# A change to a kernel

A Trainium2 kernel in raw Bass. Each change is traced through the code before it is run; then its result is given, and at the end why.

## The inputs

The reference program's inputs, by name, type and shape:

~~~text
L0_attn_a_x: float32 [4, 512, 256]
L0_attn_a_log_decay: float32 [16]
L0_attn_a_Wq: float32 [256, 256]
L0_attn_a_Wk: float32 [256, 256]
L0_attn_a_Wv: float32 [256, 256]
L0_attn_a_Wo: float32 [256, 256]
L0_attn_a_Wg1: float32 [256, 16]
L0_attn_a_Wg2: float32 [16, 256]
L0_attn_a_norm_w: float32 [256]
L0_attn_b_Wq: float32 [256, 256]
L0_attn_b_Wk: float32 [256, 64]
L0_attn_b_Wv: float32 [256, 64]
L0_attn_b_Wout: float32 [256, 256]
L0_ffn_gate_weight: float32 [32, 256]
L0_ffn_gate_up_proj: float32 [32, 192, 256]
L0_ffn_down_proj: float32 [32, 256, 96]
~~~

## The kernel

This version passes the check below. Parts that the changes do not touch are left out, as marked.

~~~python
from contextlib import ExitStack, contextmanager
import concourse.bass as bass
import numpy as np
from concourse import mybir
F32 = mybir.dt.float32
F32R = mybir.dt.float32r
I32 = mybir.dt.int32
U32 = mybir.dt.uint32
ALU = mybir.AluOpType
ACT = mybir.ActivationFunctionType
AX = mybir.AxisListType
P = 128
B, N, D = 4, 512, 256
TT = N // P
NT = B * TT
KD = D // P
H, HD = 16, 16
KV = 4
G = H // KV
PAD = 32
# ... lines 21 to 33 stand in the diff
AREA = 4 * TT * H * HD + TT * QKV + 3 * 4 * TT * KV * HD
PASSES = (("hi", "hi"), ("hi", "lo"), ("lo", "hi"))
@contextmanager
def signals(nc):
    given = []
    def sem(name):
        given.append(nc.alloc_semaphore(name))
        return given[-1]
    yield sem
    nc.clear_and_free_semaphores(given)
    nc.all_engine_barrier()
class Area:
    def __init__(self, nc, ctx, name, columns):
        ctx.enter_context(nc.sbuf_tensor(name, [P, columns], F32))
        self.nc, self.name, self.end = nc, name, nc.sbuf_base
        self.start = self.end - 4 * columns
class Placer:
    def __init__(self, area, use):
        self.area, self.use, self.at = area, use, area.start
# ... lines 53 to 58 left out
def loaded_parts(nc, ctx, name, shape):
    hi = ctx.enter_context(nc.sbuf_tensor(f"{name}_hi", shape, F32R))
    area = Area(nc, ctx, f"{name}_area", int(np.prod(shape[1:])))
    return Parts(hi, Placer(area, name).take("lo", shape, F32R)), Placer(area, name).take("raw", shape, F32)
class Steps:
    def __init__(self, eng, sem, base=0):
        self.eng, self.sem, self.base, self.n = eng, sem, base, 0
# ... lines 66 to 68 left out
    def settle(self):
        self.eng.wait_ge(self.sem, self.base + self.n)
class Parts:
    def __init__(self, hi, lo):
        self.hi, self.lo = hi, lo
# ... lines 74 to 76 left out
    pairs = [(s, m, sp, mp) for s, m in zip(stationary, moving) for sp, mp in PASSES]
    for i, (s, m, sp, mp) in enumerate(pairs):
        last = nc.tensor.matmul(out, s.hi if sp == "hi" else s.lo, m.hi if mp == "hi" else m.lo,
                                start=start and i == 0, stop=stop and i == len(pairs) - 1,
                                skip_group_check=True)
    return last
def lightning(nc, X, ident, ps, d, routing, xs_dram, tables_loaded, first_loads, x_loaded):
    HH = H // KD
    QUADS = H // 4
    UNITS = QUADS * TT
    HT2 = TT // 2
    W = HT2 * P
    STEPS_AHEAD = UNITS // 2
    DRAIN = 11
    FINAL = 2 * QUADS + 2
    BY_ACT = 40
    with ExitStack() as ctx:
        signal = ctx.enter_context(signals(nc))
        def sb(n, shape, dt=F32):
            return ctx.enter_context(nc.sbuf_tensor(f"a_{n}", shape, dt))
        def sem(n):
            return signal(f"a_{n}")
# ... lines 99 to 112 left out
        left = sb("left", [P, 1])
# ... lines 114 to 120 left out
        xn = sb("xn", [P, HT2, D])
        xt = parts("xt", [P, KD, W])
        q_t = sb("q_t", [P, KD, N])
        k_t = sb("k_t", [P, KD, N])
# ... lines 125 to 143 left out
        norm = Norm(nc, sb, signal, "a_ln", xn, HT2)
# ... lines 145 to 161 left out
        y_ready, y_added = sem("y_ready"), sem("y_added")
        bank_front, banks_route, bank_y, bank_turned = 0, [ps[:, 1, :]] * 4, 2, 3
# ... lines 164 to 170 left out
        block = ctx.enter_context(nc.Block())
# ... lines 172 to 175 left out
        def first(b):
            return isinstance(b, int) and b == 0
# ... lines 178 to 187 left out
        def scatters_at(unit):
            for f in range(B - 1):
                at = 2 * (unit - (f + 1) * UNITS - FINAL - routing.PLACED)
                if 0 <= at < routing.ALL:
                    yield f, at
                    yield f, at + 1
# ... lines 194 to 214 left out
        def _(sp):
            first_loads(sp, 0)
            sp.dma_start(ident[:, :], d["ident"]).then_inc(ident_loaded, 16)
            for _, raw, src in early:
                sp.dma_start(raw[:, :, :], src.rearrange("p (k n) -> p k n", k=KD)).then_inc(early_loaded, 16)
            for dst, src in consts:
                sp.dma_start(dst[:, :], src).then_inc(const_loaded, 16)
            for _, raw, src in late:
                sp.dma_start(raw[:, :, :], src.rearrange("p (k n) -> p k n", k=KD)).then_inc(late_loaded, 16)
            first_loads(sp, 1)
# ... lines 225 to 400 left out
            def finish(n, q, b):
                c = TT * b + n
                if q == 0 and exists(c - 1):
                    act.wait_ge(o_ready, c)
                    if some(c - 2):
                        act.wait_ge(o_turned, c - 2)
                    nc.scalar.copy(o_t[:, (n - 1) % 2, :], ps[:, bank_o, :]).then_inc(o_sb, 1)
                if q == 3 and exists(c - 2):
                    act.wait_ge(og_turned, c - 1)
                    if some(c - 2):
                        act.wait_ge(y_ready, c - 2)
                    nc.scalar.copy(og_t.hi[:, :, :],
                                   ps[:, bank_y, 0:D].rearrange("p (k n) -> p k n", k=KD)).then_inc(og_hi, 1)
# ... lines 414 to 468 left out
            def finish(n, q, b):
                c = TT * b + n
                if q in (0, 1) and exists(c - 2):
                    heads = slice(q * HH, (q + 1) * HH)
                    pool.wait_ge(ms_ready, c - 1)
                    if some(c - 2):
                        pool.wait_ge(scaled, c - 2)
                    nc.gpsimd.tensor_tensor(rrms[:, heads], ms[:, heads], root[:, heads],
                                            ALU.pow).then_inc(rrms_ready, 1)
                if q == 2 and exists(c - 1):
                    pool.wait_ge(og_ready, c)
                    if some(c - 1):
                        pool.wait_ge(ss_ready, c - 1)
                    nc.gpsimd.tensor_tensor(sq[:, :], og[:, (n - 1) % 2, :], og[:, (n - 1) % 2, :],
                                            ALU.mult).then_inc(sq_ready, 1)
# ... lines 484 to 645 left out
class Norm:
    def __init__(self, nc, take, signal, name, xn, tiles=TT):
        def sb(n, shape):
            return take(f"{name}_{n}", shape, F32)
        def sem(n):
            return signal(f"{name}_{n}")
        self.nc, self.xn, self.tiles = nc, xn, tiles
        self.steps = 2 * tiles + 1
# ... lines 654 to 694 left out
    def high(self, eng, f, k, xt, bank):
        eng.wait_ge(self.turned, KD * f + k + 1)
        self.nc.scalar.copy(xt.hi[:, k, :], bank[:, 0:self.tiles * P]).then_inc(self.hi_ready, 1)
    def low(self, eng, f, k, xt, bank):
        eng.wait_ge(self.hi_ready, KD * f + k + 1)
        self.nc.vector.tensor_tensor(xt.lo[:, k, :], bank[:, 0:self.tiles * P], xt.hi[:, k, :].bitcast(F32),
                                     ALU.subtract).then_inc(self.lo_ready, 1)
    def wait_low(self, eng, f, k):
        eng.wait_ge(self.lo_ready, KD * f + k + 1)
class Tables:
    def __init__(self, nc, sb):
        self.upper = sb("upper", [P, P])
        self.ones = sb("ones", [P, P])
        self.w_r = sb("w_r", [P, KD, E])
        self.pad_rows = sb("pad_rows", [P, ROW])
        self.iota = sb("iota", [P, 1])
        self.shift = sb("shift", [P, 1])
        self.dummy = sb("dummy_row", [P, 1])
        self.first = sb("first", [P, E])
        self.expert = sb("expert", [P, CLASSES * E])
        self.first_row = sb("first_row", [P, E])
# ... lines 716 to 721 stand in the diff
    RINGS = 2
    ALL = TT * TOPK
    def __init__(self, nc, take, signal, name, X, ident, tables, rows, xt, tab, pads, index):
        def sb(n, shape, dt=F32):
            return take(f"{name}_{n}", shape, dt)
        def sem(n):
            return signal(f"{name}_{n}")
        self.nc, self.X, self.ident, self.tables = nc, X, ident, tables
        self.rows, self.xt, self.tab, self.pads, self.index = rows, xt, tab, pads, index
# ... lines 731 to 746 left out
        self.ones8 = sb("ones8", [P, CLASSES * E])
        self.cum = sb("cum", [P, TT, TOPK])
# ... lines 749 to 754 left out
        self.rmass = sb("rmass", [P, TT])
        self.rest = sb("rest", [P, TT, E + TOPK])
        self.found = sb("found", [P, TT, E])
# ... lines 758 to 768 stand in the diff
        self.bound = sb("bound", [P, CLASSES, E])
# ... lines 770 to 779 left out
        self.row = sb("row", [P, 1])
# ... lines 781 to 788 left out
        self.scattered = [sem(f"scattered{f}") for f in range(B)]
# ... lines 790 to 801 left out
    def x_rows(self, f):
        return self.rows[:, f % self.RINGS, :, :]
# ... lines 804 to 808 left out
    def scatter(self, pool, f, k, xs):
        t, r = k // TOPK, k % TOPK
        if k == 0:
            pool.wait_ge(self.index_ready, f + 1)
        self.nc.gpsimd.indirect_dma_start(
            xs, bass.IndirectOffsetOnAxis(self.index[:, f, t, r:r + 1].bitcast(U32), 0),
            self.x_rows(f)[:, t, :], None, bounds_check=STORED - 1, oob_is_err=True).then_inc(self.scattered[f], 16)
    def tensor(self, pe, step, f, banks):
        nc, ps = self.nc, banks
# ... lines 818 to 854 left out
    def vector(self, dve, step, f, banks):
        nc, tables = self.nc, self.tables
        steps = Steps(dve, self.vec)
        steps.n = self.vec_n
        def each(v, n):
            return v[:, :, None].broadcast_to([P, TT, n])
# ... lines 861 to 896 left out
        if step == 8:
# ... lines 898 to 912 left out
            nc.vector.tensor_reduce(self.total[:, :], self.best[:, :, :], AX.X,
                                    ALU.add).then_inc(self.chosen_ready, 1)
        if step == 9:
# ... lines 916 to 919 left out
            steps.settle()
# ... lines 921 to 926 stand in the diff
            steps.settle()
            steps(nc.vector.tensor_scalar(self.active[:, :, 1:TOPK], self.cum[:, :, 0:TOPK - 1], KEEP, None,
# ... lines 929 to 934 stand in the diff
            steps(nc.vector.tensor_reduce(self.mass[:, :], self.kept[:, :, :], AX.X, ALU.add))
            steps(nc.vector.tensor_tensor(self.key[:, :, :], self.kept[:, :, :], self.inactive[:, :, :], ALU.add))
# ... lines 937 to 941 left out
            steps(nc.vector.reciprocal(self.rmass[:, :], self.mass_c[:, :]))
# ... lines 943 to 952 stand in the diff
                                  banks[3][:, TT * E:(TT + 2) * E].rearrange("p (c e) -> p c e", e=E)
# ... lines 954 to 958 left out
            nc.vector.tensor_scalar(self.index[:, f, :, :], self.placed8[:, :, :], -1.0, None,
                                    ALU.add).then_inc(self.index_ready, 1)
# ... lines 961 to 963 left out
        for n, (after, tiles) in enumerate(PHASES):
# ... lines 965 to 973 left out
    def count_tiles(self, dve, f):
        nc, tables = self.nc, self.tables
        steps = Steps(dve, self.lst)
        steps.n = self.lst_n
# ... lines 978 to 988 left out
    def list_tiles(self, dve, step, n, tiles):
        nc, tables = self.nc, self.tables
        steps = Steps(dve, self.lst)
        steps.n = self.lst_n
        final = n == len(PHASES) - 1
        Q = (1, 2, CLASSES)[n]
# ... lines 995 to 997 left out
        def each(v, q=Q):
            return v[:, None, :].broadcast_to([P, q, E])
# ... lines 1000 to 1022 left out
        if step == 14:
# ... lines 1024 to 1052 left out
            steps(nc.vector.tensor_copy(self.tab[:, n, 0:1], self.eid[:, :]))
            nc.vector.tensor_tensor(self.tab[:, n, 1:2], self.row[:, :], tables.dummy[:, :], ALU.add).then_inc(self.listed, 1)
# ... lines 1055 to 1077 stand in the diff
            self.nc.vector.tensor_tensor(parts[:, 0:left, :], parts[:, 0:left, :], parts[:, left:2 * left, :],
# ... lines 1079 to 1094 stand in the diff
            return ctx.enter_context(nc.sbuf_tensor(f"{name}_{n}", shape, dt))
        def sem(n):
            return signal(f"{name}_{n}")
        xs = sb("xs", [P, RING, 2, ROW])
        xts = sb("xts", [P, 2, 2 * KD * P])
# ... lines 1100 to 1122 stand in the diff
                routing.wait_tiles(eng, n)
            return nc.values_load(routing.tab[at:at + 1, n, 0:1], engines=[engine], min_val=0, max_val=E - 1,
                                  skip_runtime_bounds_check_because="the tile list is clipped to the experts")
        @block.sync
        def _(sp):
            def load(i):
                u, j = i // 2, i % 2
                n, at = place(i)
                if at == 0:
                    routing.wait_tiles(sp, n)
                    for f in range(PHASES[n][0] + 1):
                        sp.wait_ge(routing.scattered[f], 16 * routing.ALL)
                    if n == LAST:
                        sp.wait_ge(pads_stored, 16 * E)
                if j == 0 and u >= RING:
                    sp.wait_ge(y_ready, u - RING + 1)
                row = nc.values_load(routing.tab[at:at + 1, n, 1:2], engines=[mybir.EngineType.SP], min_val=0,
# ... lines 1140 to 1151 stand in the diff
                for e in range(first, first + count):
                    row = nc.values_load(routing.pads[0:1, e:e + 1], engines=[mybir.EngineType.SP], min_val=0,
                                         max_val=DUMMY - P,
# ... lines 1155 to 1170 stand in the diff
                pe.wait_ge(loaded[u % RING], 32 * (u // RING + 1))
                if u >= 2:
# ... lines 1173 to 1179 left out
            def gate_up(u):
                experts_of = [expert_of(pe, mybir.EngineType.PE, 2 * u + j) for j in range(2)]
# ... lines 1182 to 1248 left out
        def _(dve):
            def gated(u):
# ... lines 1251 to 1256 left out
                nc.vector.tensor_tensor(h[:, u % 2, :, 0:INTER], up, gate[:, u % 2, :, :],
                                        ALU.mult).then_inc(h_ready, 1)
            def weigh(u):
# ... lines 1260 to 1274 stand in the diff
                    gated(u - 1)
# ... lines 1276 to 1282 stand in the diff
                for step, f in steps_at(u):
# ... lines 1284 to 1294 stand in the diff
    UNITS = KV * GROUP
    ROT = D + KV * HD
    HEADS = H + KV
    LAG = 2
    RING = LAG + 1
    LATE = 6
    with ExitStack() as ctx:
        signal = ctx.enter_context(signals(nc))
        def sb(n, shape, dt=F32):
            return ctx.enter_context(nc.sbuf_tensor(f"b_{n}", shape, dt))
        def sem(n):
            return signal(f"b_{n}")
# ... lines 1307 to 1311 left out
        ahead = Placer(area, "b")
        xt = Parts(sb("xt_hi", [P, KD, N], F32R), sb("xt_lo", [P, KD, N], F32R))
# ... lines 1314 to 1337 stand in the diff
        q_hi, k_hi, q_stacked, k_stacked = sem("q_hi"), sem("k_hi"), sem("q_stacked"), sem("k_stacked")
        q_turned, k_turned, q_parts, k_parts = sem("q_turned"), sem("k_turned"), sem("q_parts"), sem("k_parts")
# ... lines 1340 to 1344 left out
        y_ready, y_added = sem("y_ready"), sem("y_added")
        w_loaded, w_hi_done, w_lo_done = sem("w_loaded"), sem("w_hi_done"), sem("w_lo_done")
        VEC = norm.steps + 6 * TT
        FINISH = 10
        bank_values, bank_out = 6, 7
# ... lines 1350 to 1357 stand in the diff
                  (sin[:, :, :].rearrange("p t n -> p (t n)"), d["sin"])]
# ... lines 1359 to 1364 left out
        def first(b):
            return isinstance(b, int) and b == 0
        def last(b):
# ... lines 1368 to 1376 left out
        def steps_at(slot, b):
# ... lines 1378 to 1382 left out
        def slots_of(spans, slot):
            at = 0
            for begin, end, each in spans:
                if begin <= slot < end:
                    return range(at + (slot - begin) * each, at + (slot - begin + 1) * each)
                at += (end - begin) * each
            return range(0)
        def scatters_at(slot, b):
            if b == B - 2:
                for k in slots_of(((2, 10, 1), (17, 29, 2)), slot):
                    yield 0, k
            if last(b):
                for k in slots_of(((0, 10, 1), (12, 23, 2)), slot):
# ... lines 1396 to 1413 stand in the diff
            for b in range(B):
                body(b, b < B - 1)
        @block.sync
        def _(sp):
# ... lines 1418 to 1423 stand in the diff
            load_down(sp)
        @block.tensor
        def _(pe):
            def prepare(slot, f):
                if slot == 6:
                    if not first(f):
                        pe.wait_ge(q_parts, PAIRS * f)
                        pe.wait_ge(k_parts, PAIRS * f)
                    for k in range(KD):
                        norm.turn(pe, f, k, ident, ps[:, 4 + k, :])
                if 9 <= slot < 9 + TT:
                    t = slot - 9
                    if t == 0:
                        norm.wait_low(pe, f, KD - 1)
# ... lines 1438 to 1525 left out
            def finish(slot, b):
                if slot == 3:
                    turn_values(KV - 1, b)
                if slot == 4:
                    turn_heads(0, b)
                if slot == (5 if last(b) else 7):
                    turn_heads(1, b)
                if slot == 6:
                    project(0, b)
                if slot == 9:
                    project(1, b)
# ... lines 1537 to 1567 left out
        def _(act):
# ... lines 1569 to 1589 left out
            def q_out(f, i):
                act.wait_ge(q_turned, PAIRS * f + i + 1)
                nc.scalar.copy(q_t[:, i, :], ps[:, turn_bank(f, i), :]).then_inc(q_parts, 1)
            def finish(slot, b):
                if slot in (5, 8):
                    y = 0 if slot == 5 else 1
                    act.wait_ge(heads_turned, 2 * b + y + 1)
                    if y == 1:
                        act.wait_ge(y_ready, 2 * b + 1)
                    nc.scalar.copy(heads_t.hi[:, :, :],
                                   heads_bank(y, b).rearrange("p (k n) -> p k n", k=KD)).then_inc(heads_hi, 1)
            def body(b, more):
                for u in range(UNITS):
# ... lines 1603 to 1605 left out
                        q_out(b, LATE + u // 2 - 1)
# ... lines 1607 to 1612 stand in the diff
                        last_use = (UNITS - 1 - u) // RING * RING + u
                        act.wait_ge(values_done, UNITS * (b - 1) + last_use + 1)
                    nc.scalar.activation(probs[:, u % RING, :, :], ps[:, 2 * (u % 2):2 * (u % 2) + 2, :], ACT.Exp,
                                         scale=float(HD) ** -0.5).then_inc(exp_done, 1)
# ... lines 1617 to 1630 left out
        def _(pool):
            def prepare(slot, f):
                if slot == 1 and not first(f):
                    norm.invert(pool, f)
                if 11 <= slot < 11 + TT:
                    t = slot - 11
                    pool.wait_ge(qkv_sb, TT * f + t + 1)
                    nc.gpsimd.tensor_tensor(squares[:, t, :], raw[:, t, 0:ROT], raw[:, t, 0:ROT],
                                            ALU.mult).then_inc(squares_done, 1)
# ... lines 1640 to 1643 left out
            def body(b, more):
                for u in range(UNITS):
                    if more:
# ... lines 1647 to 1654 stand in the diff
            routing.exponent(pool)
# ... lines 1656 to 1660 left out
            nc.gpsimd.memset(v_pad[:, :, :, HD:HD + 1], 1.0).then_inc(zeroed, 1)
# ... lines 1662 to 1669 stand in the diff
            half = HD // 2
            def rotate(t, f, steps):
                def table(v, o, n):
                    return v[:, t, None, o:o + n].broadcast_to([P, HEADS, n])
                rows, cos_term, sin_term = (v[:, t, 0:ROT].rearrange("p (h e) -> p h e", e=HD)
# ... lines 1675 to 1686 left out
            def prepare(slot, f, done):
# ... lines 1688 to 1694 stand in the diff
                        dve.wait_ge(q_turned, PAIRS * f)
                    norm.scale(dve, f, x_of(f))
# ... lines 1697 to 1707 left out
                if slot == 15:
                    steps.settle()
                    nc.vector.tensor_scalar(mean_sq[:, 0, :], ssq[:, 0, :], 1.0 / D, 1e-6, ALU.mult, ALU.add)
                    nc.vector.tensor_scalar(mean_sq[:, 1, :], ssq[:, 1, :], 1.0 / (KV * HD), 1e-6, ALU.mult,
                                            ALU.add).then_inc(mean_ready, 1)
# ... lines 1713 to 1778 left out
            def body(b, more):
                done = 0
                for u in range(UNITS):
# ... lines 1782 to 1793 left out
                    for step, f in steps_at(u, b):
                        if step == 0:
# ... lines 1796 to 1807 stand in the diff
                if slot == 5:
# ... lines 1809 to 1813 left out
                                    ALU.subtract).then_inc(w_lo_done, 1)
# ... lines 1815 to 1839 stand in the diff
    with ExitStack() as ctx:
        signal = ctx.enter_context(signals(nc))
        def sb(n, shape, dt=F32):
            return ctx.enter_context(nc.sbuf_tensor(n, shape, dt))
        X = sb("X", [P, NT, D])
        ident = sb("ident", [P, P])
        ps = ctx.enter_context(nc.psum_tensor("ps", [P, 8, N], F32))
        w_gu = sb("w_gu", [P, KD, WIDE])
        area = Area(nc, ctx, "area", AREA)
        w_d = {use: Placer(area, use).take("w_d", [P, E * D], F32) for use in ("f", "g")}
        tables = Tables(nc, sb)
        rows = sb("route_rows", [P, Routing.RINGS, TT, ROW])
# ... lines 1852 to 1870 stand in the diff
        def first_loads(sp, part):
            if part == 0:
                sp.dma_start(X[:, 0:TT, :], x_rows[:, 0:TT, :]).then_inc(x_loaded[0], 16)
                return
            sp.dma_start(X[:, TT:NT, :], x_rows[:, TT:NT, :]).then_inc(x_loaded[1], 16)
            for dst, src in loads:
                sp.dma_start(dst, src).then_inc(tables_loaded, 16)
# ... lines 1878 to 1886 stand in the diff
        def steps_at(u):
            if u < Routing.STEPS:
                yield u, B - 1
        def scatters_at(u, scattered):
            left = (Routing.ALL - scattered) // 2
            if u < left:
                yield B - 2, scattered + 2 * u
                yield B - 2, scattered + 2 * u + 1
            at = 2 * (u - Routing.PLACED)
# ... lines 1896 to 1934 stand in the diff
    out = np.zeros((w.shape[0], n), w.dtype)
    out[:, :w.shape[1]] = w
    return out
def constants():
# ... lines 1939 to 1952 left out
    c["part"] = np.broadcast_to((P * j + 1).astype(f), (P, NT)).copy()
    c["dummy"] = (DUMMY + P * np.maximum(i - 2 * E, 0)).astype(f)[:, None].copy()
# ... lines 1955 to 1962 stand in the diff
    angle = np.arange(N, dtype=f)[:, None] * (f(1.0) / scale)[None, :]
    sin, cos = np.sin(angle), np.cos(angle)
# ... lines 1965 to 1996 left out
~~~

## The check

Each version is built for the chip and then run in the instruction-level simulator with its race detector on. The run must end, and the outputs must be finite and agree with the reference within bounds. A version can fail by a data race, a semaphore race, a deadlock, NaN or inf, wrong values, a read of memory that it has not written, or a refusal by the build. The simulator fills memory that was never written with NaN and refuses most reads of bytes that still belong to an earlier tile.

## Change 1, to the kernel above

~~~diff
--- before.py
+++ after.py
@@ -21,13 +21,17 @@
 E, TOPK, KEEP = 32, 8, 0.8
 INTER = 96
 QKV = D + 2 * KV * HD
-ROW = D + E
+ROW = D + 2 * E
 ROOM = NT * P + P
 DUMMY = E * ROOM
+NOWHERE = 1 << 20
 CLASSES = 4
 COVERED = 96
 STORED = DUMMY + E * P
 PARTS_AT = 212960
+RESULTS = 16
+LATER = 11
+RESULTS_AT = PARTS_AT - RESULTS * 2 * D * 4
 TILES = NT * P * TOPK // P + E
 PHASES = ((1, 32), (2, 32), (3, TILES - 64))
 WIDE = E * 2 * INTER
@@ -716,6 +720,7 @@
         self.carry = sb("carry", [P, E])
         self.whole = sb("whole", [P, NT])
         self.part = sb("part", [P, NT])
+        self.slot = sb("slot", [P, TT])
 class Routing:
     STEPS = 15
     PLACED = 13
@@ -758,11 +763,12 @@
         self.others = self.shift
         self.chosen = sb("chosen", [P, TT, E])
         self.before = sb("before", [P, TT + 1, E])
-        self.place = sb("place", [P, TT, E])
-        self.placed8 = sb("placed8", [P, TT, TOPK])
+        self.place = self.found
+        self.placed8 = self.cum
         self.count = sb("count", [P, 2, E])
         self.real = sb("real", [P, 2, E])
         self.full = sb("full", [P, E, NT])
+        self.nth = self.full[:, 0:TT * E // NT, :].rearrange("p (t a) b -> p t (a b)", t=TT)
         self.covered = sb("covered", [P, CLASSES, E])
         self.whole = sb("whole", [P, E])
         self.begin = sb("begin", [P, CLASSES, E])
@@ -921,6 +927,10 @@
             steps(nc.vector.tensor_tensor(self.renorm[:, :, :], self.best[:, :, :], each(self.rtotal, TOPK),
                                           ALU.mult))
             steps.settle()
+            steps(nc.vector.tensor_tensor_scan(self.nth.rearrange("p t e -> p (t e)"),
+                                               self.ones8[:, 0:TT * E],
+                                               self.chosen[:, :, :].rearrange("p t e -> p (t e)"), 0.0, ALU.mult,
+                                               ALU.add))
             for t in range(TT):
                 steps(nc.vector.tensor_tensor_scan(self.cum[:, t, :], self.ones8[:, 0:TOPK], self.renorm[:, t, :],
                                                    0.0, ALU.mult, ALU.add))
@@ -929,6 +939,9 @@
                                           ALU.is_lt))
             steps.settle()
         if step == 10:
+            steps(nc.vector.scalar_tensor_tensor(out=self.x_rows(f)[:, :, D + E:ROW], in0=self.nth,
+                                                 scalar=float(f * TT * P * TOPK), in1=each(tables.slot, E),
+                                                 op0=ALU.add, op1=ALU.add))
             steps(nc.vector.tensor_tensor(self.kept[:, :, :], self.best[:, :, :], self.active[:, :, :], ALU.mult))
             steps(nc.vector.tensor_scalar(self.inactive[:, :, :], self.active[:, :, :], -1.0, None, ALU.add))
             steps.settle()
@@ -943,10 +956,11 @@
             steps(nc.vector.tensor_tensor(self.found[:, :, :], self.prob[:, :, 0:E], self.rest[:, :, 0:E],
                                           ALU.subtract))
             steps.settle()
-            steps(nc.vector.tensor_tensor(self.x_rows(f)[:, :, D:ROW], self.found[:, :, :], each(self.rmass, E),
+            steps(nc.vector.tensor_tensor(self.x_rows(f)[:, :, D:D + E], self.found[:, :, :], each(self.rmass, E),
                                           ALU.mult))
         if step == 12:
             dve.wait_ge(self.pos_ready, f + 1)
+            steps.settle()
             steps(nc.vector.tensor_tensor(self.place[:, :, :], banks[3][:, 0:TT * E].rearrange("p (t e) -> p t e", e=E),
                                           self.chosen[:, :, :], ALU.mult))
             nc.vector.tensor_copy(self.count[:, :, :],
@@ -1055,23 +1069,35 @@
         self.lst_n = steps.n
     def wait_tiles(self, eng, n):
         eng.wait_ge(self.listed, n + 1)
-class Gather:
+class Results:
     RING = 2
     FOLDS = TOPK.bit_length() - 1
-    def __init__(self, nc, sem, X, parts, index, ys_dram):
-        self.nc, self.X, self.parts, self.index, self.ys_dram = nc, X, parts, index, ys_dram
-        self.fetched = [sem(f"fetched{i}") for i in range(self.RING)]
+    def __init__(self, nc, sem, X, ys, slots, parts, y_dram):
+        self.nc, self.X, self.ys, self.slots, self.parts, self.y_dram = nc, X, ys, slots, parts, y_dram
+        self.scattered = [sem(f"scattered{i}") for i in range(RESULTS)]
+        self.loaded = [sem(f"loaded{i}") for i in range(self.RING)]
         self.folded, self.added = sem("folded"), sem("added")
-    def fetch(self, pool, k):
-        t, r = k // TOPK, k % TOPK
-        if r == 0 and t >= self.RING:
-            pool.wait_ge(self.added, t - self.RING + 1)
-        row = self.index[:, t // TT, t % TT, r:r + 1].bitcast(U32)
-        self.nc.gpsimd.indirect_dma_start(self.parts[:, t % self.RING, r, :], None, self.ys_dram,
-                                          bass.IndirectOffsetOnAxis(row, 0), bounds_check=STORED - 1,
-                                          oob_is_err=True).then_inc(self.fetched[t % self.RING], 16)
+    def at(self, u):
+        return (u + LATER - TILES // 2) % RESULTS
+    def wait_free(self, eng, u):
+        if u >= RESULTS:
+            eng.wait_ge(self.scattered[self.at(u)], 32 * (u // RESULTS))
+    def wait_scattered(self, eng, pairs):
+        for u in range(max(0, pairs - RESULTS), pairs):
+            eng.wait_ge(self.scattered[self.at(u)], 32 * (u // RESULTS + 1))
+    def scatter(self, pool, u):
+        i = self.at(u)
+        for j in range(2):
+            self.nc.gpsimd.indirect_dma_start(
+                self.y_dram, bass.IndirectOffsetOnAxis(self.slots[:, i, j:j + 1].bitcast(U32), 0), self.ys[:, i, j, :],
+                None, bounds_check=NT * P * TOPK - 1, oob_is_err=False).then_inc(self.scattered[i], 16)
+    def load(self, sp, t):
+        if t >= self.RING:
+            sp.wait_ge(self.added, t - self.RING + 1)
+        rows = self.y_dram[t * P * TOPK:(t + 1) * P * TOPK, :].rearrange("(p r) n -> p r n", r=TOPK)
+        sp.dma_start(self.parts[:, t % self.RING, :, :], rows).then_inc(self.loaded[t % self.RING], 16)
     def add(self, dve, t):
-        dve.wait_ge(self.fetched[t % self.RING], 16 * TOPK * (t // self.RING + 1))
+        dve.wait_ge(self.loaded[t % self.RING], 16 * (t // self.RING + 1))
         parts, left = self.parts[:, t % self.RING, :, :], TOPK
         for fold in range(self.FOLDS):
             left //= 2
@@ -1079,16 +1105,16 @@
                                          ALU.add).then_inc(self.folded, 1)
             dve.wait_ge(self.folded, self.FOLDS * t + fold + 1)
         self.nc.vector.tensor_tensor(self.X[:, t, :], self.X[:, t, :], parts[:, 0, :], ALU.add).then_inc(self.added, 1)
-def experts(nc, ident, ps, name, routing, w_gu, w_d, xs_dram, ys_dram, gather, steps_at, scatters_at, fetches_at,
-            adds_at, wait_weights):
+def experts(nc, ident, ps, name, routing, w_gu, w_d, xs_dram, results, steps_at, scatters_at, results_at, loads_at,
+            adds_at, out_rows, wait_weights):
     RING = 8
-    OUTS = 4
     PAIRS = TILES // 2
     LAST = len(PHASES) - 1
     GU = 2 * INTER
     FLUSH = 4
     PADS_AT = 20
     PADS = 4
+    LOADED = (COVERED // 2, COVERED // 2, COVERED // 2 + 16, PAIRS)
     with ExitStack() as ctx:
         signal = ctx.enter_context(signals(nc))
         def sb(n, shape, dt=F32):
@@ -1100,23 +1126,20 @@
         gate = sb("gate", [P, 2, 2, INTER])
         h = sb("h", [P, 2, 2, P])
         hts = sb("hts", [P, 2, 2 * P])
-        ys = sb("ys", [P, OUTS, 2, D])
         loaded = [sem(f"loaded{i}") for i in range(RING)]
         turned, xt_sb, gu_ready, silu_done = sem("turned"), sem("xt_sb"), sem("gu_ready"), sem("silu_done")
         h_zero, h_ready, h_turned, ht_sb = sem("h_zero"), sem("h_ready"), sem("h_turned"), sem("ht_sb")
         down_ready, y_ready, pads_stored = sem("down_ready"), sem("y_ready"), sem("pads_stored")
-        y_stored = [sem(f"y_stored{i}") for i in range(OUTS)]
+        out_stored = sem("out_stored")
         bank_x, bank_gu, bank_h, bank_y = (0, 2), (3, 4), 5, (6, 7)
         bank_route = [ps[:, 1, :]] * 4
         starts = [sum(tiles for _, tiles in PHASES[:n]) for n in range(len(PHASES))]
-        assert nc.sbuf_base <= PARTS_AT
+        print(name, nc.sbuf_base, RESULTS_AT)
+        assert nc.sbuf_base <= RESULTS_AT
         block = ctx.enter_context(nc.Block())
         def place(i):
             n = max(n for n, start in enumerate(starts) if start <= i)
             return n, i - starts[n]
-        def wait_stored(eng, pairs):
-            for i in range(OUTS):
-                eng.wait_ge(y_stored[i], 32 * len(range(i, pairs, OUTS)))
         def expert_of(eng, engine, i):
             n, at = place(i)
             if at == 0:
@@ -1140,12 +1163,6 @@
                                      max_val=STORED - P,
                                      skip_runtime_bounds_check_because="the tile list is clipped to the rows")
                 sp.dma_start(xs[:, u % RING, j, :], xs_dram[bass.ds(row, P), :]).then_inc(loaded[u % RING], 16)
-                return row
-            def store(u, rows):
-                sp.wait_ge(y_ready, u + 1)
-                for j in range(2):
-                    sp.dma_start(ys_dram[bass.ds(rows[j], P), :],
-                                 ys[:, u % OUTS, j, :]).then_inc(y_stored[u % OUTS], 16)
             def store_pads(first, count):
                 if first == 0:
                     routing.wait_tiles(sp, LAST)
@@ -1155,16 +1172,28 @@
                                          skip_runtime_bounds_check_because="an expert has at most every token")
                     sp.dma_start(xs_dram[bass.ds(row, P), :],
                                  routing.tables.pad_rows[:, :]).then_inc(pads_stored, 16)
-            held = {}
+            def load_results(t):
+                if t % TT == 0:
+                    results.wait_scattered(sp, LOADED[t // TT])
+                results.load(sp, t)
+                if out_rows is not None and t >= results.RING:
+                    store(t - results.RING)
+            def store(t):
+                sp.wait_ge(results.added, t + 1)
+                sp.dma_start(out_rows[:, t, :], results.X[:, t, :]).then_inc(out_stored, 16)
             wait_weights(sp)
-            for u in range(PAIRS + RING):
+            for u in range(PAIRS + 3 * TT):
                 if u < PAIRS:
-                    held[u] = [load(2 * u), load(2 * u + 1)]
-                if u >= RING:
-                    store(u - RING, held.pop(u - RING))
+                    load(2 * u)
+                    load(2 * u + 1)
                 if PADS_AT <= u < PADS_AT + E // PADS:
                     store_pads(PADS * (u - PADS_AT), PADS)
-            wait_stored(sp, PAIRS)
+                for t in loads_at(u):
+                    load_results(t)
+            if out_rows is not None:
+                for t in range(NT - results.RING, NT):
+                    store(t)
+                sp.wait_ge(out_stored, 16 * NT)
         @block.tensor
         def _(pe):
             def turn(u):
@@ -1260,15 +1289,17 @@
                 experts_of = [expert_of(dve, mybir.EngineType.DVE, 2 * u + j) for j in range(2)]
                 dve.wait_ge(loaded[u % RING], 32 * (u // RING + 1))
                 dve.wait_ge(down_ready, u + 1)
-                if u >= OUTS:
-                    dve.wait_ge(y_stored[u % OUTS], 32 * (u // OUTS))
+                results.wait_free(dve, u)
+                i = results.at(u)
+                for j in range(2):
+                    nc.vector.tensor_copy(results.slots[:, i, j:j + 1], xs[:, u % RING, j, bass.ds(experts_of[j] + D + E, 1)])
                 for j in range(2):
                     share = xs[:, u % RING, j, bass.ds(experts_of[j] + D, 1)]
-                    ins = nc.vector.tensor_scalar(ys[:, u % OUTS, j, :], ps[:, bank_y[u % 2], j * D:(j + 1) * D], share,
+                    ins = nc.vector.tensor_scalar(results.ys[:, i, j, :], ps[:, bank_y[u % 2], j * D:(j + 1) * D], share,
                                                   None, ALU.mult)
                 ins.then_inc(y_ready, 1)
             nc.vector.memset(h[:, :, :, INTER:], 0.0).then_inc(h_zero, 1)
-            for u in range(PAIRS + FLUSH):
+            for u in range(PAIRS + 3 * TT):
                 if 0 <= u - 4 < PAIRS:
                     weigh(u - 4)
                 if 0 <= u - 1 < PAIRS:
@@ -1276,7 +1307,7 @@
                 for step, f in steps_at(u):
                     routing.vector(dve, step, f, bank_route)
                 for t in adds_at(u):
-                    gather.add(dve, t)
+                    results.add(dve, t)
         @block.gpsimd
         def _(pool):
             for u in range(PAIRS + FLUSH):
@@ -1284,11 +1315,12 @@
                     routing.gpsimd(pool, step, f)
                 for f, k in scatters_at(u):
                     routing.scatter(pool, f, k, xs_dram)
-                for k in fetches_at(u):
-                    if k == 0:
-                        wait_stored(pool, COVERED // 2)
-                    gather.fetch(pool, k)
-def attention(nc, X, ident, ps, d, area, routing, xs_dram, gather, load_down):
+                for v in results_at(u):
+                    pool.wait_ge(y_ready, v + 1)
+                    results.scatter(pool, v)
+            if out_rows is None:
+                results.wait_scattered(pool, PAIRS - LATER)
+def attention(nc, X, ident, ps, d, area, routing, xs_dram, results, load_down):
     PAIRS = H // 2
     SRC = 4 * HD
     GROUP = TT * 2
@@ -1314,24 +1346,28 @@
         work = ahead.take("work", [P, TT * H * SRC], F32)
         raw = ahead.take("raw", [P, TT, QKV], F32)
         k_stack = ahead.take("k_stack", [P, TT * KV, 3 * SRC], F32)
-        q_t = sb("q_t", [P, PAIRS, N], F32R)
-        k_t = sb("k_t", [P, 2 * KV, N], F32R)
         v_pad = sb("v_pad", [P, TT, KV, PAD])
         ssq = sb("ssq", [P, 2, TT])
         mean_sq = sb("mean_sq", [P, 2, TT])
         rrms = sb("rrms", [P, 2, TT])
         root = sb("root", [P, 2, TT])
+        xn = work[:, 0:TT * D].rearrange("p (t n) -> p t n", t=TT)
+        norm = Norm(nc, sb, signal, "ln", xn)
+        q_t = sb("q_t", [P, PAIRS, N], F32R)
+        k_t = sb("k_t", [P, 2 * KV, N], F32R)
+        print("kt end", nc.sbuf_base, RESULTS_AT + (RESULTS - LATER) * 2 * D * 4)
+        assert nc.sbuf_base <= RESULTS_AT + (RESULTS - LATER) * 2 * D * 4
         probs = sb("probs", [P, RING, 2, N])
         enc = sb("enc", [P, N])
         rsum = sb("rsum", [P, TT, G])
         heads = sb("heads", [P, TT, D])
         heads_t = Parts(sb("heads_t_hi", [P, KD, 2 * P], F32R), sb("heads_t_lo", [P, KD, 2 * P], F32R))
-        xn = work[:, 0:TT * D].rearrange("p (t n) -> p t n", t=TT)
+        assert nc.sbuf_base <= PARTS_AT
+        print("attn end", nc.sbuf_base)
         term1 = work[:, 0:TT * ROT].rearrange("p (t n) -> p t n", t=TT)
         term2 = work[:, TT * ROT:2 * TT * ROT].rearrange("p (t n) -> p t n", t=TT)
         squares = work[:, 2 * TT * ROT:3 * TT * ROT].rearrange("p (t n) -> p t n", t=TT)
         q_stack = work[:, :].rearrange("p (r c) -> p r c", c=SRC)
-        norm = Norm(nc, sb, signal, "ln", xn)
         vec, const_loaded, zeroed, root_set = sem("vec"), sem("const_loaded"), sem("zeroed"), sem("root_set")
         qkv_ready, qkv_sb, squares_done = sem("qkv_ready"), sem("qkv_sb"), sem("squares_done")
         mean_ready, rrms_ready, rotated = sem("mean_ready"), sem("rrms_ready"), sem("rotated")
@@ -1350,8 +1386,7 @@
         banks_route = [ps[:, 4, :], ps[:, 5, :], ps[:, 4, :], ps[:, 7, :]]
         ROUTE = {10: 0, 11: 1, 12: 2, 16: 4, 17: 5, 18: 6, 20: 7, 22: 8, 24: 9, 26: 10, 29: 11, 30: 12, 31: 13}
         ROUTE_LAST = {10: 0, 11: 1, 12: 2, 13: 4, 14: 5, 15: 6, 16: 7, 17: 8, 18: 9, 19: 10, 21: 11, 22: 12, 23: 13, 24: 14}
-        FETCHES = TT * TOPK
-        FETCH_FIRST = 2 * FETCHES + 2 * TOPK
+        LATE_PAIRS = range(TILES // 2 - LATER, TILES // 2)
         block = ctx.enter_context(nc.Block())
         consts = [(w_out_raw[:, :, :].rearrange("p k n -> p (k n)"), d["Wout"]),
                   (cos[:, :, :].rearrange("p t n -> p (t n)"), d["cos"]),
@@ -1396,18 +1431,12 @@
                     yield 1, k
                 for k in slots_of(((23, UNITS, 2),), slot):
                     yield 2, k
-        def fetches_at(slot, b):
+        def results_at(slot, b):
             if b < 0:
-                for k in slots_of(((17, 25, 2),), slot):
-                    yield 2 * FETCHES + k
-            if b == 0:
-                for k in slots_of(((2, 10, 1), (17, 25, 1)), slot):
-                    yield FETCH_FIRST + k
-            if b == 1:
-                for k in slots_of(((2, 10, 1), (17, 29, 2)), slot):
-                    yield 3 * FETCHES + k
+                for i in slots_of(((2, 5, 1), (17, 21, 2)), slot):
+                    yield LATE_PAIRS[i]
         def adds_at(slot, b):
-            sums = {-1: {3: 7}, 0: {1: 8, 3: 9, 13: 10, 28: 11}, 1: {13: 12, 23: 13, 27: 14, 31: 15}}
+            sums = {-1: {6: 4, 10: 5, 26: 6, 30: 7}, 0: {1: 8, 3: 9, 13: 10, 28: 11}, 1: {13: 12, 23: 13, 27: 14, 31: 15}}
             if b in sums and slot in sums[b]:
                 yield sums[b][slot]
         def batches(body):
@@ -1418,6 +1447,10 @@
             sp.dma_start(w_qkv_raw[:, :], d["WqkvB"]).then_inc(w_loaded, 16)
             for dst, src in consts:
                 sp.dma_start(dst, src).then_inc(const_loaded, 16)
+            for t in range(TT, NT):
+                if t == 3 * TT:
+                    results.wait_scattered(sp, TILES // 2)
+                results.load(sp, t)
             sp.wait_ge(q_turned, PAIRS * B)
             sp.wait_ge(k_turned, PAIRS * B)
             sp.wait_ge(v_copied, KV * B)
@@ -1607,6 +1640,8 @@
                     if more:
                         prepare(u, b + 1)
                     act.wait_ge(logits_ready, UNITS * b + u + 1)
+                    if u == 0 and first(b):
+                        results.wait_scattered(act, TILES // 2)
                     if u >= RING:
                         act.wait_ge(values_done, UNITS * b + u - RING + 1)
                     elif not first(b):
@@ -1647,8 +1682,8 @@
                         prepare(u, b + 1)
                     for step, f in steps_at(u, b):
                         routing.gpsimd(pool, step, f)
-                    for k in fetches_at(u, b):
-                        gather.fetch(pool, k)
+                    for v in results_at(u, b):
+                        results.scatter(pool, v)
                     for f, k in scatters_at(u, b):
                         routing.scatter(pool, f, k, xs_dram)
             norm.exponent(pool)
@@ -1662,8 +1697,8 @@
             pool.wait_ge(root_set, 1)
             for slot in range(UNITS):
                 prepare(slot, 0)
-                for k in fetches_at(slot, -1):
-                    gather.fetch(pool, k)
+                for v in results_at(slot, -1):
+                    results.scatter(pool, v)
             batches(body)
         @block.vector
         def _(dve):
@@ -1688,7 +1723,7 @@
                 steps = Steps(dve, vec, f * VEC)
                 steps.n = done
                 if slot == 0:
-                    dve.wait_ge(gather.added, TT * (f + 1))
+                    dve.wait_ge(results.added, TT * (f + 1))
                     norm.statistics(dve, steps, f, x_of(f))
                 if slot == 5:
                     if not first(f):
@@ -1796,12 +1831,12 @@
                             dve.wait_ge(y_added, 2 * (f + 1))
                         routing.vector(dve, step, f, banks_route)
                     for t in adds_at(u, b):
-                        gather.add(dve, t)
+                        results.add(dve, t)
             done = 0
             routing.set_constants()
             for slot in range(UNITS):
                 for t in adds_at(slot, -1):
-                    gather.add(dve, t)
+                    results.add(dve, t)
                 if slot == 23:
                     dve.wait_ge(zeroed, 3)
                 done = prepare(slot, 0, done)
@@ -1815,25 +1850,6 @@
             batches(body)
             for slot in range(FINISH):
                 finish(slot, B - 1)
-def finish(nc, X, gather, fetched, added, out_rows):
-    with ExitStack() as ctx:
-        signal = ctx.enter_context(signals(nc))
-        out_stored = signal("o_out_stored")
-        block = ctx.enter_context(nc.Block())
-        @block.sync
-        def _(sp):
-            for t in range(NT):
-                sp.wait_ge(gather.added, t + 1)
-                sp.dma_start(out_rows[:, t, :], X[:, t, :]).then_inc(out_stored, 16)
-            sp.wait_ge(out_stored, 16 * NT)
-        @block.gpsimd
-        def _(pool):
-            for k in range(fetched, NT * TOPK):
-                gather.fetch(pool, k)
-        @block.vector
-        def _(dve):
-            for t in range(added, NT):
-                gather.add(dve, t)
 def program(nc, d, out):
     x_rows = d["x"].rearrange("b (t p) n -> p (b t) n", p=P)
     out_rows = out.rearrange("b (t p) n -> p (b t) n", p=P)
@@ -1852,19 +1868,21 @@
         route_xt = sb("route_xt", [P, KD, N])
         tab = sb("tab", [P, len(PHASES), 2], I32)
         pads = sb("pads", [P, E], I32)
-        index = {use: sb(f"index_{use}", [P, B, TT, TOPK], I32) for use in ("f", "g")}
+        index = sb("index", [P, B, TT, TOPK], I32)
         xs_dram = nc.dram_tensor("expert_rows", (STORED, ROW), F32, kind="Internal").ap()
-        ys_dram = nc.dram_tensor("result_rows", (STORED, D), F32, kind="Internal").ap()
-        parts = nc.alloc_sbuf_tensor_at("parts", [P, Gather.RING, TOPK, D], F32, offset=PARTS_AT)
+        y_dram = nc.dram_tensor("result_rows", (NT * P * TOPK, D), F32, kind="Internal").ap()
+        slots = sb("result_slots", [P, RESULTS, 2], I32)
+        ys = nc.alloc_sbuf_tensor_at("ys", [P, RESULTS, 2, D], F32, offset=RESULTS_AT)
+        parts = nc.alloc_sbuf_tensor_at("parts", [P, Results.RING, TOPK, D], F32, offset=PARTS_AT)
         x_loaded = [signal(f"x_loaded{i}") for i in range(2)]
         tables_loaded, pad_loaded = signal("tables_loaded"), signal("pad_loaded")
-        gu_loaded, dummy_stored, ys_cleared = signal("gu_loaded"), signal("dummy_stored"), signal("ys_cleared")
+        gu_loaded, dummy_stored = signal("gu_loaded"), signal("dummy_stored")
         down_loaded = {use: signal(f"down_loaded_{use}") for use in ("f", "g")}
         loads = [(tables.upper[:, :], d["upper"]), (tables.w_r[:, :, :].rearrange("p k n -> p (k n)"), d["Wr"]),
                  (tables.iota[:, :], d["iota"]), (tables.first_row[:, :], d["first_row"]),
                  (tables.carry[:, :], d["carry"]), (tables.whole[:, :], d["whole"]), (tables.part[:, :], d["part"]),
                  (tables.shift[:, :], d["shift"]), (tables.dummy[:, :], d["dummy"]), (tables.first[:, :], d["first"]),
-                 (tables.expert[:, :], d["expert"]), (tables.ones[:, :], d["all_ones"])]
+                 (tables.expert[:, :], d["expert"]), (tables.ones[:, :], d["all_ones"]), (tables.slot[:, :], d["slot"])]
         Routing.TABLES = len(loads)
         def load_down(sp, use):
             sp.dma_start(w_d[use][:, :], d["Wdown"]).then_inc(down_loaded[use], 16)
@@ -1878,9 +1896,6 @@
             sp.dma_start(tables.pad_rows[:, :], d["pad_rows"]).then_inc(pad_loaded, 16)
             sp.dma_start(w_gu[:, :, :], d["Wgu"].rearrange("p (k n) -> p k n", k=KD)).then_inc(gu_loaded, 16)
             load_down(sp, "f")
-            for e in range(E):
-                rows = STORED // E
-                sp.dma_start(ys_dram[e * rows:(e + 1) * rows, :], d["zeros"]).then_inc(ys_cleared, 16)
             sp.wait_ge(pad_loaded, 16)
             sp.dma_start(xs_dram[DUMMY:STORED, :].rearrange("(b p) n -> p b n", p=P),
                          tables.pad_rows[:, None, :].broadcast_to([P, E, ROW])).then_inc(dummy_stored, 16)
@@ -1896,39 +1911,45 @@
             if left <= u and 0 <= at < Routing.ALL:
                 yield B - 1, at
                 yield B - 1, at + 1
-        def fetches_at(u):
-            at = 2 * (u - COVERED // 2 - 4)
-            if 0 <= at < 2 * Routing.ALL:
-                yield at
-                yield at + 1
-        def adds_at(u):
-            at = u - COVERED // 2 - 10
-            if at >= 0 and at % 4 == 0:
-                yield at // 4
+        def results_at(u, scattered, last):
+            busy = Routing.PLACED + Routing.ALL // 2
+            pairs = TILES // 2 if last else TILES // 2 - LATER
+            left = (Routing.ALL - scattered) // 2
+            if left <= u < Routing.PLACED:
+                yield u - left
+            if u == busy:
+                for v in range(max(0, Routing.PLACED - left), pairs):
+                    yield v
+        def sums_at(u, last):
+            first, count = (70, NT) if last else (74, TT)
+            at = u - first
+            if at >= 0 and at % 2 == 0 and at // 2 < count:
+                yield at // 2
         def weights_ready(use):
             def wait(eng):
                 eng.wait_ge(gu_loaded, 16)
                 eng.wait_ge(down_loaded[use], 16)
                 eng.wait_ge(dummy_stored, 16)
-                eng.wait_ge(ys_cleared, 16 * E)
             return wait
         for use in ("f", "g"):
             with signals(nc) as of_routing, ExitStack() as held:
                 def take(n, shape, dt=F32):
                     return held.enter_context(nc.sbuf_tensor(n, shape, dt))
                 routing = Routing(nc, take, of_routing, f"{use}_route", X, ident, tables, rows, route_xt, tab, pads,
-                                  index[use])
-                gather = Gather(nc, lambda n: signal(f"{use}_{n}"), X, parts, index[use], ys_dram)
+                                  index)
+                results = Results(nc, lambda n: signal(f"{use}_result_{n}"), X, ys, slots, parts, y_dram)
                 if use == "f":
                     lightning(nc, X, ident, ps, d, routing, xs_dram, tables_loaded, first_loads, x_loaded)
                     scattered = 8
                 else:
-                    attention(nc, X, ident, ps, d, area, routing, xs_dram, folding, lambda sp: load_down(sp, "g"))
+                    attention(nc, X, ident, ps, d, area, routing, xs_dram, held_results, lambda sp: load_down(sp, "g"))
                     scattered = 18
-                experts(nc, ident, ps, use, routing, w_gu, w_d[use], xs_dram, ys_dram, gather, steps_at,
-                        lambda u: scatters_at(u, scattered), fetches_at, adds_at, weights_ready(use))
-                folding = gather
-        finish(nc, X, gather, 2 * TT * TOPK, 2 * TT - 1, out_rows)
+                final = use == "g"
+                experts(nc, ident, ps, use, routing, w_gu, w_d[use], xs_dram, results, steps_at,
+                        lambda u: scatters_at(u, scattered), lambda u: results_at(u, scattered, final),
+                        lambda u: sums_at(u, final), lambda u: sums_at(u, final), out_rows if final else None,
+                        weights_ready(use))
+                held_results = results
 def halves(w):
     return np.ascontiguousarray(w.reshape(KD, P, -1).transpose(1, 0, 2).reshape(P, -1))
 def columns(w, n):
@@ -1955,8 +1976,10 @@
     c["shift"] = (P * i).astype(f)[:, None] - c["dummy"]
     c["first"] = c["first_row"] - f(1)
     c["expert"] = np.broadcast_to(np.tile(np.arange(E), CLASSES).astype(f), (P, CLASSES * E)).copy()
-    c["zeros"] = np.zeros((STORED // E, D), f)
     c["pad_rows"] = np.zeros((P, ROW), f)
+    c["pad_rows"][:, D + E:] = NOWHERE
+    t = np.arange(TT)
+    c["slot"] = (TOPK * (t[None, :] * P + i[:, None]) - TOPK * t[None, :] - 1).astype(f)
     c["head_rows"] = (i[:, None] // HD == np.arange(P // HD)[None, :]).astype(f)
     c["diagonal"] = np.repeat(c["head_rows"], PAD, axis=1)
     scale = f(10000.0) ** (np.arange(0, HD, 2, dtype=f) / f(HD))
~~~

### Trace

1. The diff, hunk by hunk.
   - Constants: ROW 288→320, NOWHERE, RESULTS=16, LATER=11, RESULTS_AT = 212960 − 32768 = 180192.
   - `tables.slot` is added. `place` aliases `found`, `placed8` aliases `cum`, and `nth` is a view of `full`.
   - Routing step 9 gains a scan, step 10 writes columns D+E:ROW and narrows its old write to D:D+E, and step 12 gains a `settle`.
   - `Gather` becomes `Results`, with semaphores `scattered[16]`, `loaded[2]`, `folded` and `added`.
   - `experts` drops its own `ys` and `y_stored`. It scatters from fixed `results.ys`, loads and adds results, and stores the output.
   - `attention` moves `norm`, `q_t` and `k_t`, scatters the last 11 pairs, loads tiles 4..15, and adds an ACT wait.
   - `finish` and the clearing of `ys_dram` go. `y_dram` has 16384 rows. New `sums_at`, `slot` and pad constants.

2. Row numbers. `nth` is an inclusive scan over (t, e), so a chosen expert of rank r in 1..8 has 8t + r. Adding `slot` = 8(128t + p) − 8t − 1 and f·4096 gives f·4096 + 8(128t + p) + r − 1. For t=0, p=0, r=1, f=0 this is 0. For f=3, t=3, p=127, r=8 it is 12288 + 4095 = 16383. Every row of `y_dram` is named once, so removing the clear leaves no unwritten row. Pads carry 1048576, above the bound 16383, with `oob_is_err=False`.

3. Aliases. `nth` needs 128 floats: `full[:, 0:8, :]` is 8·16 = 128. `ones8[:, 0:128]` is its full width. `cum` is read for `active` in step 9, while `placed8` belongs to the placement in step 12. `found` is last read in step 10, and the new `steps.settle()` in step 12 precedes the write of `place`. The ring reuse wait for `x_rows(f)` at step 10 is in omitted lines, so that point stays undecided.

4. Legality of the new operands. `tensor_copy` into I32 `slots` reads SBUF fp32 on VectorE. The scan and `scalar_tensor_tensor` stay in SBUF. The parts buffer ends at 212960 + 16384 = 229344, below 229376.

5. Reuse of `ys` in `experts`. `at(u) = (u + 11 − 80) % 16`. Pair 0 takes slot 11 and pair 16 takes it again after `wait_ge(scattered[11], 32)`. Two DMAs of 16 each make 32, and pair 16 cannot increment before that wait passes. Only the full sum is waited for, so the counts hold.

6. End of `experts` for "f". `results_at` stops at `TILES // 2 - LATER` = 69. `wait_scattered(pool, 69)` closes pairs 0..68 only, so pairs 69..79 still sit in `ys` when attention begins. Their slots: at(69) = 0, at(70) = 1, at(73) = 4, at(79) = 10. Pairs 64..68, already scattered, are in slots 11..15.

7. Which attention buffers lie there? The bound is `nc.sbuf_base <= RESULTS_AT + (RESULTS - LATER) * 2 * D * 4`, i.e. 180192 + 10240 = 190432, taken after `k_t`. It lets `k_t` run through slots 0..4, which hold pairs 69..73, not finished ones. Does `k_t` reach 180192? Printed sizes in bytes:
   - X 16384, ident 512, `w_gu` 49152, area 34816: 100864.
   - tables about 3600, `rows` 10240, `route_xt` at least 4096, tab/pads/index/slots about 800: near 119600.
   - Printed Routing tensors (full 2048; rest and before 640 each; several of 512): about 8000, with omitted ones besides.
   - Attention: `xt` 8192, `v_pad` 2048, `q_t` 16384, `k_t` 16384: 43008. That reaches about 170600.
   - `Wout` raw 2048 and `WqkvB` raw 3072, with high parts of 5120 more, plus the omitted Routing tensors, carry it to about 185000.
   
   The total is not exact. The area is already filled by `work`, `raw` and `k_stack` (4096 + 1536 + 3072 = 8704 floats = AREA), so the weights need room elsewhere unless omitted lines place them in another area. An end inside slots 0..4 is strongly indicated.

8. Who orders the scatters of pairs 69..73 before the writes of `k_t`? Pool issues pairs 69, 70, 71 at prologue slots 2, 3, 4, and 72, 73 at slot 17 (`(17, 21, 2)`). Six of the eight slices of batch 0's `k_t` must be complete before its first logits, in body u=0. The new ACT wait `results.wait_scattered(act, TILES // 2)` follows `act.wait_ge(logits_ready, ...)`, so it guards `probs` and is too late for `k_t`. SP waits for 80 pairs only at `t == 3 * TT`, and DVE consumes that tile in body b=1. In the prologue `dve.wait_ge(results.added, 4)` rests on sums made in `experts`. Tiles 4..7 are loaded with no scatter wait beyond 69 pairs. Pool issuing the DMA earlier is no completion: the Trainium skill on DMA says only the full completion increment shows that a transfer is done. The writes of `k_t` can therefore meet DMA reads of `ys`, with no printed wait between.

9. `probs` and the later attention buffers: `probs` is written by ACT after its wait for all 80 pairs, and `enc` and `heads` come downstream of it. That part closes. `Norm` was moved below `q_t`, so it stays under slot 0 if `k_t` alone crosses.

10. Final `experts`, "g". `sums_at` uses first=70, count=16, so t falls at u = 70 + 2t: t=0 at 70, t=10 at 90, t=11 at 92, t=15 at 100. Both SP and DVE run `range(PAIRS + 3 * TT)` = range(92), last u = 91. Tiles 11..15 are neither loaded nor added, so `results.added` ends at 11. SP then runs `store(14)`, which waits for 15. Nothing else increments `added`, so the run would hang there. For "f" the loads fall at u = 74..80, inside 92.

11. Ranking. The hang of step 10 is certain if execution reaches the end of the second expert stage. The unordered reuse of steps 6 to 8 comes earlier, in attention's prologue, and the detector is on throughout. It depends on a space total that is very likely but not exact, while the missing wait holds on every schedule. The forecast is a data race between the late result scatters and the `k_t` writes, with the hang behind it should the overlap not occur.

Verdict before the run: it fails with a data race (chance of passing: 3 in 100).

### Result

The version failed with a data race.

~~~text
RaceCondition: Single-core race (core 0)
WRITE(b_k_t) without proper synchronization with prior op READ(ys_51) that updates f_result_scattered0 to 144, but this WRITE only waited on f_result_scattered0 >= 128. The prior op is SDMA packets on SWDGE queue 0 (qPoolDynamic) engines 0,1,2,3,4,5,6,7,8,9,10,11,12,13,14,15 (#266 on engine 0).
Prior Instruction I-17328 :  PL DMACopy out=[dt.float32@result_rows_set:[[256, 16384], [1, 256]]] in=[dt.float32@ys_51_set:[[8192, 128], [1, 256]], dt.uint32@result_slots_set:[[32, 128], [1, 1]], R[Pool_val_16383_17326]] queue=qPoolDynamic mode=Copy oob_is_err=False cce_op=AluOpType.bypass single_packet=False ant_dge_precooked=False  update:S[f_result_scattered0]+=16
Current Instruction I-17812 : DVE TensorCopy wait:S[b_k_turned]>=4 out=[dt.float32r@b_k_t_set+1536:[[4096, 128], [1, 512]]] in=[dt.float32@ps_set+512:[[4096, 128], [1, 512]]]  update:S[b_k_parts]++1
~~~

## Trying a fix

Steps 6 to 8 found it: `f_result_scattered0` at 144 is pair 69's first DMA (128 + 16), still reading slot 0 of `ys` under `b_k_t`. `at` must put held pairs 69..79 in slots 5..15, as the bound assumes. Step 10's short loops are mended too.

~~~diff
--- before.py
+++ after.py
@@ -1079,5 +1079,5 @@
         self.folded, self.added = sem("folded"), sem("added")
     def at(self, u):
-        return (u + LATER - TILES // 2) % RESULTS
+        return (u - TILES // 2) % RESULTS
     def wait_free(self, eng, u):
         if u >= RESULTS:
@@ -1183,5 +1183,5 @@
                 sp.dma_start(out_rows[:, t, :], results.X[:, t, :]).then_inc(out_stored, 16)
             wait_weights(sp)
-            for u in range(PAIRS + 3 * TT):
+            for u in range(PAIRS + 6 * TT):
                 if u < PAIRS:
                     load(2 * u)
@@ -1300,5 +1300,5 @@
                 ins.then_inc(y_ready, 1)
             nc.vector.memset(h[:, :, :, INTER:], 0.0).then_inc(h_zero, 1)
-            for u in range(PAIRS + 3 * TT):
+            for u in range(PAIRS + 6 * TT):
                 if 0 <= u - 4 < PAIRS:
                     weigh(u - 4)
~~~

Pairs 64..68 now use slots 0..4, and Pool waits for them before attention; `k_t` is bounded to those slots. ACT waits for all 80 pairs before `probs`. Counts and space totals stay the same, since 80 is a multiple of 16. The loops now reach u = 103, past tile 15 at u = 100. The risk is a fault that the race hid, such as batch 2's 64-pair coverage or an early write to a later attention buffer. Chance of passing: 76 in 100.

The patched version passed the check.

The run confirms that the two mends together pass; the patched version was not run on a chip. The slot formula cures the fault: the held pairs stay clear of `k_t` with no wait added, so their overlap with the attention prologue is kept. The longer loops remove step 10's unmatched wait, but no run tested either hunk alone, and none showed the hang. The risks that the forecast named did not show. The counts do not rest on 80 being a multiple of 16: any fixed shift in `at` gives each slot one pair in every sixteen, so `u // RESULTS` stays the number of its earlier uses.

## Why change 1 failed

The deciding rule, from the Trainium skill's page on DMA, is that only the full completion increment shows a transfer done, so a compute instruction should not write bytes that a DMA reads until that increment is known, as by a wait for it. Before the change `ys` belonged to `experts`, and `wait_stored(sp, PAIRS)` drained its stores. A chip could be harmed: a late DMA could send `k_t` values into result rows. This was not tried on a chip.

The trace in hindsight. The forecast was right. Steps 6 to 8 decided it, naming slot 0, pair 69 and `k_t`. Step 7's "carry it to about 185000" is false and leans on left-out lines. The reported copy starts 1536·4 = 6144 bytes into `k_t` and is 2048 long, so meeting slot 0 needs a base above 172000 and, with 16384 bytes in `k_t`, an end above 188384; the assert caps it at 190432. That settles step 7's doubt: `k_t` reaches slot 4.

Step 10's hang recounts correctly: `range(92)` stops at u = 91, tile 15 needs u = 100, and `store(14)` waits for 15. No run showed it, as the race stopped the failing version first. Step 3 leaves the reuse of `x_rows` to omitted lines.

To carry over. When a later stage's buffer may overlap a ring that is only partly drained, compute the slots of the undrained entries and compare them with the address bound asserted for that buffer. Where a buffer overlaps such entries, check that a wait for their full completion counts is ordered before its first write into their bytes. A wait placed before a later buffer's write does not cover it.
